# A change to a kernel

A Trainium2 kernel in raw Bass. Each change is traced through the code before it is run; then its result is given, and at the end why.

## The inputs

From the reference program:

~~~python
kernel_name = 'mk_xattn_ffn_d1_seqx_r8_09ea27'
~~~

The reference program's inputs, by name, type and shape:

~~~text
x: float32 [16, 64, 256]
ctx_2048: float32 [16, 64, 256]
L0_xattn_w: float32 [256]
L0_xattn_u: float32 [256]
L0_ffn_gate_w: float32 [256, 32]
L0_ffn_w_gate: float32 [32, 256, 96]
L0_ffn_w_up: float32 [32, 256, 96]
L0_ffn_w_down: float32 [32, 96, 256]
~~~

## The kernel

This version passes the check below. Parts that the changes do not touch are left out, as marked.

~~~python
from contextlib import ExitStack
import concourse.bass as bass
from concourse import mybir
F32 = mybir.dt.float32
F32R = mybir.dt.float32r
BF16 = mybir.dt.bfloat16
ALU = mybir.AluOpType
ACT = mybir.ActivationFunctionType
AX = mybir.AxisListType
P = 128
TOP = 8
EPS = 1e-5
START_MAX = -1e38
RESET = -2e38
NO_WEIGHT = -1e4
class Chain:
    def __init__(self, engine, sem):
        self.engine, self.sem, self.count, self.turn = engine, sem, 0, None
    def link(self, instruction):
        self.count += 1
        instruction.then_inc(self.sem, 1)
        at = self.count if self.turn is None else self.turn * self.per_turn + self.count
        self.engine.wait_ge(self.sem, at)
    def enter(self, turn, per_turn):
        self.turn, self.per_turn, self.entered = turn, per_turn, self.count
    def leave(self, turns):
        assert self.count - self.entered == self.per_turn, (self.count - self.entered, self.per_turn)
        self.count += (turns - 1) * self.per_turn
        self.turn = None
class Unit:
    def __init__(self, n, tile, tiles, slot, norms, capped):
        self.n, self.tile, self.tiles, self.slot = n, tile, tiles, slot
        self.first_norm, self.second_norm = norms or (None, None)
        self.capped = capped
def program(nc, x, ctx_in, decay, bonus, gate_w, w_gate, w_up, w_down, out):
    NB, S, C = x.shape
    E, _, INTER = w_gate.shape
    T = NB * S
    TILES = T // P
    HALF = T // 2
    HT = TILES // 2
    KT = C // P
    BPT = P // S
    NT = 2
    BK = NT * BPT * KT
    SP1 = S + 1
    CAP = 2 * (T * TOP // E)
    FT = E * INTER // P
    EG = 4
    GT = EG * INTER // P
    GF = EG * INTER
    GROUPS = E // EG
    assert GT * P == GF and CAP >= HALF and KT == 2 and GROUPS % 2 == 0
    PART = KT * GF
    assert PART == GT * C
# ... lines 56 to 61 left out
    with ExitStack() as stack:
        def sb(name, shape, dt=F32):
            return stack.enter_context(nc.sbuf_tensor(name, shape, dt))
        def sem(name):
            return stack.enter_context(nc.semaphore(name))
        ident = sb("ident", [P, P])
        ident_bf = sb("ident_bf", [P, P], BF16)
        ones_bf = sb("ones_bf", [P, P], BF16)
# ... lines 70 to 73 left out
        table_in, table_out = sb("table_in", [P, 1]), sb("table_out", [P, 1])
        neg_half = sb("neg_half", [P, HT])
        decay_sb = sb("decay_sb", [P, KT])
        bonus_sb = sb("bonus_sb", [P, KT])
# ... lines 78 to 81 left out
        x_sb = sb("x_sb", [P, TILES, C])
        ctx_sb = sb("ctx_sb", [P, HT, C])
        ctx_tile = sb("ctx_tile", [P, 1, C])
        x1 = sb("x1", [P, TILES, C])
        h_hi = sb("h_hi", [P, KT, T], F32R)
        h_lo = sb("h_lo", [P, KT, T], F32R)
        route = sb("route", [3 * E, T], BF16)
        counts = sb("counts", [P, E])
        def sets(name, shape, dt=F32):
            return [sb(f"{name}{i}", shape(n), dt) for i, n in enumerate((NT, NT, 1))]
        PAIRS = BPT * KT
        stats, mv = sets("stats", lambda n: [P, n, 6]), sets("mv", lambda n: [P, n, 2])
# ... lines 94 to 101 left out
        def route_sets(name, shape, dt=F32):
            return [sb(f"{name}{i}", shape(n), dt) for i, n in enumerate((HT, 1))]
        expd, replaced, rank, wts, rest = (
            route_sets(name, lambda n: [P, n, E]) for name in ("expd", "replaced", "rank", "wts", "rest"))
# ... lines 106 to 118 left out
        t_lo = [sb(f"t_lo{i}", [P, HALF], F32R) for i in range(2)]
        y_sb = sb("y_sb", [P, KT, HALF])
        bank = [stack.enter_context(nc.psum_tensor(f"bank{i}", [P, 512], F32)) for i in range(8)]
        y_ps, g_ps, u_ps, w_ps = bank[0:2], (bank[2], bank[6]), bank[3], bank[4]
        k_ps = [bank[0], bank[2], bank[5]]
        mixed_ps = k_ps
        v_ps = [bank[1], bank[3], bank[5][:, 256:512]]
        h_ps = [bank[1], bank[3], bank[7]]
        logits_ps = [bank[4][:, 0:HT * E], bank[7][:, 256:256 + E]]
        ranks_ps = [bank[4][:, 0:(HT + 1) * E], bank[7][:, 288:288 + 2 * E]]
        parts_ps = [bank[4][:, 256:512].bitcast(BF16), bank[7][:, 384:384 + P // 2].bitcast(BF16)]
        out_ps = (bank[5], bank[7])
        x_landed = [sem(f"x_landed{i}") for i in range(3)]
        ctx_landed, tile_landed = sem("ctx_landed"), sem("tile_landed")
        small_landed = sem("small_landed")
        raw_landed = [sem(f"raw_landed{i}") for i in range(2)]
        out_stored = sem("out_stored")
        pool_chain, dve_chain, act_chain = sem("pool_chain"), sem("dve_chain"), sem("act_chain")
        consts_ready, settled, tables_ready = sem("consts_ready"), sem("settled"), sem("tables_ready")
        silu_fetched = sem("silu_fetched")
        gate_hi_ready, gate_ready = sem("gate_hi_ready"), sem("gate_ready")
        var_ready, rstd_ready = sem("var_ready"), sem("rstd_ready")
        k_normed, k_turned, v_turned = sem("k_normed"), sem("k_turned"), sem("v_turned")
        k_ready, v_ready, steps_ready = sem("k_ready"), sem("v_ready"), sem("steps_ready")
        den_ready, inv_ready, e2v_ready = sem("den_ready"), sem("inv_ready"), sem("e2v_ready")
        expo_ready, fact_ready, mixed_ready, mixed_turned = sem("expo_ready"), sem("fact_ready"), sem("mixed_ready"), sem("mixed_turned")
        h_normed, h_turned, h_hi_ready, h_lo_ready = sem("h_normed"), sem("h_turned"), sem("h_hi_ready"), sem("h_lo_ready")
        logits_ready, max_ready, expd_ready = sem("logits_ready"), sem("max_ready"), sem("expd_ready")
        mask_ready, ranks_ready, parts_ready, parts_turned, route_ready = sem("mask_ready"), sem("ranks_ready"), sem("parts_ready"), sem("parts_turned"), sem("route_ready")
        ev_ready, h_lo_kept = sem("ev_ready"), sem("h_lo_kept")
        w_hi_ready, w_lo_ready = sem("w_hi_ready"), sem("w_lo_ready")
        w_turned, g_ready, u_ready, down_done = sem("w_turned"), sem("g_ready"), sem("u_ready"), sem("down_done")
        s_ready, t1_ready, t_ready, t_hi_ready, t_lo_ready = sem("s_ready"), sem("t1_ready"), sem("t_ready"), sem("t_hi_ready"), sem("t_lo_ready")
        y_done, y_copied, y_turned, out_ready = sem("y_done"), sem("y_copied"), sem("y_turned"), sem("out_ready")
        first_units = [Unit(n, NT * n, NT, n, (n, n + 3), False) for n in range(2)]
        LATER = HT
        def later(n):
            return Unit(n, n + 2, 1, 2, (n * 2, n * 2 + 1), True)
        early = Unit(2, HT, 1, 2, (2, 5), True)
        first_routed = Unit(0, 0, HT, 0, None, False)
        early_routed = Unit(1, HT, 1, 1, None, True)
        def later_routed(n):
            return Unit(n - 1, n + 2, 1, 1, None, True)
        ROUTED = 1 + LATER
        TURNS = GROUPS // 2
        STEPS = GROUPS * GT
        TURN_STEPS = 2 * GT
        def raw_parts(slot, part):
            r = raw[slot][:, part, :]
            if part < 2:
                return r.rearrange("p (e k i) -> p k e i", e=EG, k=KT)
            return r
        def split_view(w, slot, part):
            v = w[slot][:, part, :]
            if part < 2:
                return v.rearrange("p (k e i) -> p k e i", e=EG, k=KT)
            return v
        def up_weight(w, slot, part, k, j):
            at = k * GF + j * P
            return w[slot][:, part, at:at + P]
        def down_weight(w, slot, j, m):
            return w[slot][:, 2, j * C:(j + 1) * C].rearrange("p (c k) -> p k c", k=KT)[:, m, :]
        block = stack.enter_context(nc.Block())
        @block.sync
        def _(sp):
            for u in first_units:
                sp.dma_start(x_sb[:, u.tile:u.tile + NT, :], xt[:, u.tile:u.tile + NT, :]).then_inc(x_landed[u.n], 16)
            sp.dma_start(x_sb[:, HT:, :], xt[:, HT:, :]).then_inc(x_landed[2], 16)
            def load(slot, group):
                experts = bass.ds(group * EG, EG)
                for part, w in ((0, wg_dram), (1, wu_dram)):
                    sp.dma_start(raw[slot][:, part, :].rearrange("p (e n) -> p e n", e=EG),
                                 w[:, experts, :]).then_inc(raw_landed[slot], 16)
                sp.dma_start(raw[slot][:, 2, :].rearrange("p (n c) -> p n c", n=GT),
                             wd_dram[:, bass.ds(group * GT, GT), :]).then_inc(raw_landed[slot], 16)
            sp.dma_start(ctx_tile[:], ct[:, HT:HT + 1, :]).then_inc(tile_landed, 16)
            load(0, 0)
            load(1, 1)
            def load_context(n):
                sp.wait_ge(v_turned, n)
                sp.dma_start(ctx_tile[:], ct[:, bass.ds(n + 2, 1), :]).then_inc(tile_landed, 16)
            def reload(half, slot, it, group):
                done = it * 6 + (half * GROUPS + slot + 1) * 3
                sp.wait_ge(w_hi_ready, done)
                sp.wait_ge(w_lo_ready, done)
                load(slot, group)
            for half in range(2):
                with sp.Fori(0, TURNS - 1) as it:
                    if half == 0:
                        load_context(it + 3)
                    for slot in range(2):
                        reload(half, slot, it, it * 2 + (2 + slot))
                if half == 0:
                    for slot in range(2):
                        reload(half, slot, TURNS - 1, slot)
            for half in range(2):
                sp.wait_ge(out_ready, half + 1)
                tiles = slice(half * HT, (half + 1) * HT)
                sp.dma_start(ot[:, tiles, :], x1[:, tiles, :]).then_inc(out_stored, 16)
            sp.wait_ge(out_stored, 32)
        @block.gpsimd
        def _(pool):
            pool.sem_inc(t_lo_ready, 1)
            chain = Chain(pool, pool_chain)
            pool.memset(ident[:], 0.0)
            pool.memset(ident_bf[:], 0.0)
            pool.memset(expert3[:], 0.0)
            pool.memset(zeros_bf[:], 0.0)
            pool.memset(ones_bf[:], 1.0)
            chain.link(pool.memset(earlier[:], 1.0))
            pool.affine_select(out=ident[:], in_=ident[:], compare_op=ALU.not_equal, fill=1.0, base=0,
                               pattern=[[-1, P]], channel_multiplier=1).then_inc(consts_ready, 1)
            pool.affine_select(out=ident_bf[:], in_=ident_bf[:], compare_op=ALU.not_equal, fill=1.0, base=0,
                               pattern=[[-1, P]], channel_multiplier=1)
            pool.affine_select(out=earlier[:], in_=earlier[:], compare_op=ALU.is_gt, fill=0.0, base=0,
                               pattern=[[1, P]], channel_multiplier=-1)
            for part in range(3):
                chain.link(pool.affine_select(out=expert3[:], in_=expert3[:], compare_op=ALU.not_equal, fill=1.0,
                                              base=-part * E, pattern=[[-1, E]], channel_multiplier=1))
            pool.memset(neg_half[:], -0.5).then_inc(consts_ready, 1)
            def split_low(slot, part, group):
                pool.wait_ge(w_hi_ready, group * 3 + part + 1)
                if not isinstance(group, int) or group >= 2:
                    pool.wait_ge(down_done, (group - 1) * GT + 2)
                pool.tensor_tensor(split_view(wlo, slot, part), raw_parts(slot, part),
                                   split_view(whi, slot, part).bitcast(F32), ALU.subtract).then_inc(w_lo_ready, 1)
            pool.wait_ge(consts_ready, 2)
            def power(u, norm):
                pool.wait_ge(var_ready, norm + 1)
                pool.tensor_tensor(rstd[u.slot][:], var[u.slot][:], neg_half[:, 0:u.tiles], ALU.pow).then_inc(rstd_ready, 1)
            def state_values(u):
                pool.wait_ge(v_ready, u.n + 1)
                pool.wait_ge(steps_ready, u.n + 1)
                pool.tensor_tensor(ev2[u.slot][:], fact[u.slot][:, 3], vpad[u.slot][:], ALU.mult).then_inc(e2v_ready, 1)
            def new_values(u):
                pool.wait_ge(fact_ready, u.n + 1)
                pool.tensor_tensor(opad[u.slot][:, :, 1:], fact[u.slot][:, 0, :, 1:], vpad[u.slot][:, :, 1:],
                                   ALU.mult).then_inc(ev_ready, 1)
            def keep_low(u):
                pool.wait_ge(h_lo_ready, u.n + 1)
                pool.tensor_copy(h_lo[:, :, bass.ds(u.tile * P, P)], tile_lo[:].bitcast(F32)).then_inc(h_lo_kept, 1)
# ... lines 260 to 272 left out
            def product_low(n, k):
                pool.wait_ge(t_hi_ready, n + 2)
                pool.wait_ge(down_done, n + 1)
                pool.tensor_tensor(t_lo[k % 2][:], t_sb[:], t_hi[k % 2][:].bitcast(F32), ALU.subtract).then_inc(t_lo_ready, 1)
            def turn(half, it, front, back, final=False):
                for k in range(TURN_STEPS):
                    if front and k == 0:
                        power(front, front.first_norm)
                    product_low(it * TURN_STEPS + (half * STEPS + k), k)
                    if front and k == 5:
                        power(front, front.second_norm)
                    ahead = k // GT + 1
                    if ahead == 1 or not final:
                        split_low(ahead % 2, k % GT, it * 2 + (half * GROUPS + ahead))
                    if back and k == 0:
                        keep_low(back)
                    if front and k == 2:
                        state_values(front)
                        new_values(front)
# ... lines 292 to 294 left out
            with pool.Fori(0, TURNS - 1) as it:
                turn(1, it, None, None)
            turn(1, TURNS - 1, None, None, final=True)
        @block.scalar
        def _(act):
            act.dma_start(ctx_sb[:], ct[:, 0:HT, :]).then_inc(ctx_landed, 16)
            act.dma_start(decay_sb[:], decay.rearrange("(p k) -> p k", k=KT)).then_inc(small_landed, 16)
            act.dma_start(bonus_sb[:], bonus.rearrange("(p k) -> p k", k=KT)).then_inc(small_landed, 16)
            act.dma_start(gate_sb[:], gate_w.rearrange("(p k) e -> p k e", k=KT)).then_inc(small_landed, 16)
            act.wait_ge(small_landed, 48)
            nc.scalar.activation(gate_hi[:], gate_sb[:], ACT.Copy).then_inc(gate_hi_ready, 1)
            act.sem_inc(t_hi_ready, 1)
            act.sem_inc(silu_fetched, 1)
            chain = Chain(act, act_chain)
            def take(u, turned, at, pad, ready):
                act.wait_ge(turned, u.n + 1)
                to = pad[u.slot][:, :, 1:].rearrange("p (b k) s -> p k b s", k=KT)
                fr = at[u.slot][:, 0:KT * u.tiles * P].rearrange("p (k b s) -> p k b s", k=KT, s=S)
                nc.scalar.activation(to, fr, ACT.Copy).then_inc(ready, 1)
            def take_k(u):
                take(u, k_turned if u.slot < 2 else v_turned, k_ps, kpad, k_ready)
            def take_v(u):
                take(u, v_turned, v_ps, vpad, v_ready)
            def exps(u):
                act.wait_ge(expo_ready, u.n + 1)
                for pair, ready in ((1, steps_ready), (0, fact_ready)):
                    sign = 1.0
                    if u.slot < 2:
                        sign = -1.0
                        nc.scalar.activation(expo[u.slot][:, pair, :, 1:], diffs[u.slot][:, pair], ACT.Relu, scale=-1.0)
                        chain.link(nc.scalar.activation(expo[u.slot][:, pair + 2, :, 1:], diffs[u.slot][:, pair], ACT.Relu))
                    nc.scalar.activation(fact[u.slot][:, pair::2], expo[u.slot][:, pair::2], ACT.Exp, scale=sign).then_inc(ready, 1)
            def invert(u):
                act.wait_ge(den_ready, u.n + 1)
                inv = kpad[u.slot][:, :, 1:]
                chain.link(nc.scalar.activation(inv, diffs[u.slot][:, 1], ACT.Ln))
                nc.scalar.activation(inv, inv, ACT.Exp, scale=-1.0).then_inc(inv_ready, 1)
            def spread_experts():
                act.wait_ge(consts_ready, 2)
                nc.scalar.activation(spread[:], expert3[:, :, None].to_broadcast([3 * E, E, INTER]), ACT.Copy).then_inc(tables_ready, 1)
            def take_h(u):
                act.wait_ge(h_turned, u.n + 1)
                cols = u.tiles * P
                fr = h_ps[u.slot][:, 0:KT * cols].rearrange("p (k t) -> p k t", k=KT)
                if u.slot < 2:
                    at = u.tile * P
                    nc.scalar.activation(h_hi[:, :, at:at + cols], fr, ACT.Copy).then_inc(h_hi_ready, 1)
                else:
                    nc.scalar.activation(tile_hi[:], fr, ACT.Copy).then_inc(h_hi_ready, 1)
                    act.wait_ge(h_hi_ready, u.n + 1)
                    nc.scalar.activation(h_hi[:, :, bass.ds(u.tile * P, P)], tile_hi[:].bitcast(F32), ACT.Copy)
            def route_exps(u):
                act.wait_ge(max_ready, u.n + 1)
                for t in range(u.tiles):
                    last = nc.scalar.activation(expd[u.slot][:, t, :], logits_ps[u.slot][:, t * E:(t + 1) * E], ACT.Exp,
                                                bias=neg_max[u.slot][:, t:t + 1])
                last.then_inc(expd_ready, 1)
            def take_route(u):
                act.wait_ge(parts_turned, u.n + 1)
                cols = u.tiles * P
                fr = parts_ps[u.slot][0:3 * E, 0:cols]
                nc.scalar.activation(route[:, bass.ds(u.tile * P, cols)], fr, ACT.Copy).then_inc(route_ready, 1)
            def fetch_silu(n):
                act.wait_ge(silu_fetched, n + 1)
                nc.scalar.activation(table_out[:], table_in[:], ACT.Silu).then_inc(silu_fetched, 1)
            def split_high(slot, part, group):
                act.wait_ge(raw_landed[slot], group * 24 + (48 - slot * 24))
                if not isinstance(group, int) or group >= 2:
                    act.wait_ge(down_done, (group - 1) * GT + 2)
                nc.scalar.activation(split_view(whi, slot, part), raw_parts(slot, part), ACT.Copy).then_inc(w_hi_ready, 1)
            for stage in (take_k, take_v):
                for u in first_units:
# ... lines 367 to 381 left out
            def step(n, k, between=None):
                act.wait_ge(g_ready, n + 1)
                act.wait_ge(t1_ready, n + 1)
                nc.scalar.activation(s_sb[:], g_ps[k % 2][:], ACT.Silu).then_inc(s_ready, 1)
                if between:
                    between()
                act.wait_ge(t_ready, n + 2)
                act.wait_ge(down_done, n + 1)
                nc.scalar.activation(t_hi[k % 2][:], t_sb[:], ACT.Copy).then_inc(t_hi_ready, 1)
            def turn(half, it, front, back, routed, first_turn=False, final=False):
                def all_exps():
                    if back:
                        route_exps(routed)
                    if front:
                        exps(front)
                    fetch_silu(it * 2)
                beside = {2: all_exps}
                if first_turn:
                    beside[0] = lambda: take_route(first_routed)
                if half == 0 and not first_turn:
                    fetch_silu(it * 2 - 1)
                for k in range(TURN_STEPS):
                    step(it * TURN_STEPS + (half * STEPS + k), k, beside.get(k) if half == 0 else None)
                    if back and k == 0:
                        take_h(back)
                    if front and k == 1:
                        take_k(front)
                        take_v(front)
                    ahead = k // GT + 1
                    if ahead == 1 or not final:
                        split_high(ahead % 2, k % GT, it * 2 + (half * GROUPS + ahead))
                    if back and k == TURN_STEPS - 1:
                        take_route(routed)
            def take_y(half):
                act.wait_ge(y_done, half + 1)
                if half:
                    act.wait_ge(y_turned, half)
                nc.scalar.activation(y_sb[:, 0, :], y_ps[0][:], ACT.Copy).then_inc(y_copied, 1)
            turn(0, 0, later(3), later(2), later_routed(2), first_turn=True)
            with act.Fori(1, TURNS - 1) as it:
                turn(0, it, later(it + 3), later(it + 2), later_routed(it + 2))
            turn(0, TURNS - 1, None, later(TURNS + 1), later_routed(TURNS + 1))
            take_y(0)
            with act.Fori(0, TURNS - 1) as it:
                turn(1, it, None, None, None)
            turn(1, TURNS - 1, None, None, None, final=True)
            take_y(1)
        @block.tensor
        def _(pe):
            def turn_kv(u):
                if u is first_units[0]:
                    pe.wait_ge(consts_ready, 1)
                pe.wait_ge(k_normed, u.n + 1)
                if u.slot < 2:
                    context = ctx_sb[:, u.tile:u.tile + u.tiles, :]
                else:
                    pe.wait_ge(tile_landed, (u.n - 1) * 16)
                    if u is not early:
                        pe.wait_ge(h_normed, u.n)
                    context = ctx_tile[:]
                for to, src, turned in ((k_ps[u.slot], normed[u.slot][:], k_turned), (v_ps[u.slot], context, v_turned)):
                    if turned is v_turned and u.slot < 2:
                        pe.wait_ge(ctx_landed, 16)
                    for t in range(u.tiles):
                        rows = src[:, t, :].rearrange("p (c k) -> p k c", k=KT)
                        for k in range(KT):
                            at = (k * u.tiles + t) * P
                            last = nc.tensor.transpose(to[:, at:at + P], rows[:, k, :], ident[:])
                    last.then_inc(turned, 1)
            def turn_mixed(u):
                pe.wait_ge(mixed_ready, u.n + 1)
                for t in range(u.tiles):
                    for k in range(KT):
                        at = (t * KT + k) * P
                        last = nc.tensor.transpose(mixed_ps[u.slot][:, at:at + P],
                                                   mixed[u.slot][:, (k * u.tiles + t) * P:(k * u.tiles + t + 1) * P], ident[:])
                last.then_inc(mixed_turned, 1)
            def turn_h(u):
                pe.wait_ge(h_normed, u.n + 1)
                if u.slot == 2:
                    pe.wait_ge(route_ready, u.n - 1)
                for t in range(u.tiles):
                    rows = normed[u.slot][:, t, :].rearrange("p (c k) -> p k c", k=KT)
                    for k in range(KT):
                        at = (k * u.tiles + t) * P
                        last = nc.tensor.transpose(h_ps[u.slot][:, at:at + P], rows[:, k, :], ident[:])
                last.then_inc(h_turned, 1)
            def logits(u):
                if u is first_routed:
                    pe.wait_ge(gate_ready, 1)
                for t in range(u.tiles):
                    if t % NT == 0:
                        pe.wait_ge(h_hi_ready, u.n + (t // NT + 1 if u is first_routed else 2))
                        pe.wait_ge(h_lo_ready, u.n + (t // NT + 1 if u is first_routed else 2))
                    if u is first_routed:
                        cols = slice((u.tile + t) * P, (u.tile + t + 1) * P)
                        hi, lo = h_hi[:, :, cols], h_lo[:, :, cols]
                    else:
                        hi, lo = tile_hi[:], tile_lo[:]
                    terms = [(a, b, k) for k in range(KT) for a, b in ((hi, gate_hi), (hi, gate_lo), (lo, gate_hi))]
                    for n, (a, b, k) in enumerate(terms):
                        last = nc.tensor.matmul(logits_ps[u.slot][:, t * E:(t + 1) * E], a[:, k, :], b[:, k, :],
                                                start=(n == 0), stop=(n == len(terms) - 1))
                last.then_inc(logits_ready, 1)
            def ranks(u):
                pe.wait_ge(mask_ready, u.n + 1)
                if u is first_routed:
                    pe.wait_ge(consts_ready, 2)
                to = ranks_ps[u.slot]
                if u.capped:
                    for t in range(u.tiles):
                        for s in range(t + 1):
                            nc.tensor.matmul(to[:, t * E:(t + 1) * E], (earlier if s == t else ones_bf)[:], mask[u.slot][:, s, :],
                                             start=(s == 0), stop=(s == t))
                for s in range(u.tiles):
                    last = nc.tensor.matmul(to[:, u.tiles * E:(u.tiles + 1) * E], ones_bf[:], mask[u.slot][:, s, :],
                                            start=(s == 0), stop=(s == u.tiles - 1))
                last.then_inc(ranks_ready, 1)
            def turn_parts(u):
                pe.wait_ge(parts_ready, u.n + 1)
                to = parts_ps[u.slot]
                for t in range(u.tiles):
                    last = nc.tensor.transpose(to[0:3 * E, t * P:(t + 1) * P], parts[u.slot][:, t, :], ident_bf[:])
                last.then_inc(parts_turned, 1)
            def project(n, half, part, slot, j, odd, group):
                tokens = slice(half * HALF, (half + 1) * HALF)
                ps, ready = ((g_ps[odd], g_ready), (u_ps, u_ready))[part]
                if part == 1:
                    pe.wait_ge(t_ready, n + 1)
                elif not isinstance(n, int) or n >= 2:
                    pe.wait_ge(s_ready, n - 1)
                if j == 0:
                    pe.wait_ge(w_hi_ready, group * 3 + (part + 1))
                    pe.wait_ge(w_lo_ready, group * 3 + (part + 1))
                terms = [(w, h, k) for k in range(KT) for w, h in ((whi, h_hi), (whi, h_lo), (wlo, h_hi))]
                for i, (w, h, k) in enumerate(terms):
                    last = nc.tensor.matmul(ps[:], up_weight(w, slot, part, k, j), h[:, k, tokens],
                                            start=(i == 0), stop=(i == len(terms) - 1))
                last.then_inc(ready, 1)
            def weights(n, half, tile):
                pe.wait_ge(t1_ready, n + 1)
                nc.tensor.matmul(w_ps[:], spread[:].rearrange("p e i -> p (e i)")[:, bass.ds(tile * P, P)],
                                 route[:, half * HALF:(half + 1) * HALF], start=True, stop=True).then_inc(w_turned, 1)
            def down(n, slot, j, odd, group):
                if j == 0:
                    pe.wait_ge(w_hi_ready, group * 3 + 3)
                    pe.wait_ge(w_lo_ready, group * 3 + 3)
                pe.wait_ge(t_hi_ready, n + 2)
                for m in range(KT):
                    nc.tensor.matmul(y_ps[m][:], down_weight(whi, slot, j, m), t_hi[odd][:], start=False, stop=False)
                    nc.tensor.matmul(y_ps[m][:], down_weight(wlo, slot, j, m), t_hi[odd][:], start=False, stop=False)
                pe.wait_ge(t_lo_ready, n + 2)
                for m in range(KT):
                    last = nc.tensor.matmul(y_ps[m][:], down_weight(whi, slot, j, m), t_lo[odd][:], start=False, stop=False)
                last.then_inc(down_done, 1)
            def keep_clock(count):
                for i in range(count):
                    nc.tensor.matmul(bank[7][:], zeros_bf[:, 0:P], zeros_bf[:], start=(i == 0), stop=(i == count - 1))
            def start_sums():
                for m in range(KT):
                    nc.tensor.matmul(y_ps[m][:], zeros_bf[:, 0:P], zeros_bf[:], start=True, stop=False)
            def end_sums():
                for m in range(KT):
                    last = nc.tensor.matmul(y_ps[m][:], zeros_bf[:, 0:P], zeros_bf[:], start=False, stop=True)
                last.then_inc(y_done, 1)
            def turn_output(half):
                pe.wait_ge(y_copied, 2 * (half + 1))
                if half:
                    pe.wait_ge(out_ready, half)
                for t in range(HT):
                    to = out_ps[t // 2]
                    for k in range(KT):
                        at = ((t % 2) * KT + k) * P
                        last = nc.tensor.transpose(to[:, at:at + P], y_sb[:, k, t * P:(t + 1) * P], ident[:])
                last.then_inc(y_turned, 1)
            def turn(half, it, front, back, routed, first_turn=False, last_turn=False):
                for k in range(TURN_STEPS):
                    n = it * TURN_STEPS + (half * STEPS + k)
                    slot, j = k // GT, k % GT
                    if half or not first_turn or k:
                        project(n, half, 1, slot, j, k % 2, it * 2 + (half * GROUPS + slot))
                    if back and first_turn and k == 1:
                        turn_h(back)
                    if first_turn and k == 0:
                        pe.wait_ge(route_ready, ROUTED if half else 1)
                        if half == 0:
                            pe.wait_ge(tables_ready, 1)
                    weights(n, half, it * TURN_STEPS + k)
                    if front and k == 1:
                        turn_kv(front)
                    if back and k == 1:
                        logits(routed)
                    if back and k == 3:
                        ranks(routed)
                    if front and k == 5:
                        turn_mixed(front)
                    if back and k == 5:
                        turn_parts(routed)
                    if half == 0 and first_turn and k == 0:
                        keep_clock(5)
                    elif k < TURN_STEPS - 1 or not last_turn:
                        project(n + 1, half, 0, (k + 1) // GT % 2, (k + 1) % GT, (k + 1) % 2,
                                it * 2 + (half * GROUPS + (k + 1) // GT))
                    elif half == 0:
                        pe.wait_ge(h_lo_kept, LATER)
                        project(n + 1, 1, 0, 0, 0, 0, GROUPS)
                    if k > 0:
                        down(n - 1, (k - 1) // GT, (k - 1) % GT, (k - 1) % 2, it * 2 + (half * GROUPS + (k - 1) // GT))
                    elif not first_turn:
                        down(n - 1, 1, GT - 1, 1, None)
                    else:
                        if half:
                            turn_output(0)
                        start_sums()
                    if back and k == 0 and not first_turn:
                        turn_h(back)
            pe.sem_inc(down_done, 2)
# ... lines 599 to 617 left out
            with pe.Fori(1, TURNS - 1) as it:
                turn(0, it, later(it + 3), later(it + 2), later_routed(it + 2))
            turn(0, TURNS - 1, None, later(TURNS + 1), later_routed(TURNS + 1), last_turn=True)
            down(STEPS - 1, 1, GT - 1, 1, None)
            end_sums()
            turn(1, 0, None, None, None, first_turn=True)
            with pe.Fori(1, TURNS - 1) as it:
                turn(1, it, None, None, None)
            turn(1, TURNS - 1, None, None, None, last_turn=True)
            down(2 * STEPS - 1, 1, GT - 1, 1, None)
            end_sums()
            turn_output(1)
        @block.vector
        def _(dve):
# ... lines 632 to 643 left out
            def settle():
                dve.sem_inc(settled, 1)
            def link_settled(instruction):
                chain.link(instruction)
                settle()
            def norm_stats(u, src):
                for t in range(u.tiles):
                    last = nc.vector.bn_stats(stats[u.slot][:, t, :], src[:, u.tile + t, :])
                link_settled(last)
                for t in range(u.tiles):
                    last = nc.vector.bn_aggr(mv[u.slot][:, t, :], stats[u.slot][:, t, :])
                link(last)
                nc.vector.tensor_scalar(var[u.slot][:], mv[u.slot][:, :, 1], EPS, None, ALU.add).then_inc(var_ready, 1)
            def norm_apply(u, src, ready, norm):
                dve.wait_ge(rstd_ready, norm + 1)
                for t in range(u.tiles):
                    last = nc.vector.tensor_scalar(normed[u.slot][:, t, :], src[:, u.tile + t, :], mv[u.slot][:, t, 0:1],
                                                   rstd[u.slot][:, t:t + 1], ALU.subtract, ALU.mult)
                last.then_inc(ready, 1)
            def stats_x(u):
                dve.wait_ge(x_landed[u.slot], 16)
                norm_stats(u, x_sb)
            def norm_x(u):
                norm_apply(u, x_sb, k_normed, u.first_norm)
            def tables():
                dve.wait_ge(small_landed, 48)
                dve.wait_ge(gate_hi_ready, 1)
                nc.vector.tensor_tensor(gate_lo[:], gate_sb[:], gate_hi[:].bitcast(F32), ALU.subtract).then_inc(gate_ready, 1)
                by = decays[:].rearrange("p (b k) s -> p b k s", k=KT)
                for k in range(KT):
                    nc.vector.tensor_scalar(by[:, :, k, 1:], by[:, :, k, 1:], decay_sb[:, k:k + 1], None, ALU.add)
                link(nc.vector.memset(decays[:, :, 0:1], RESET))
            def flat(a):
                return a.rearrange("p b s -> p (b s)")
# ... lines 678 to 697 left out
            def state_q(u):
                dve.wait_ge(steps_ready, u.n + 1)
                e, a2, a, e2 = (fact[u.slot][:, q] for q in range(4))
                den = diffs[u.slot][:, 1]
                link(nc.vector.tensor_tensor_scan(flat(state[u.slot][:, 1]), flat(a2), flat(e2), 0.0, ALU.mult, ALU.add))
                dve.wait_ge(fact_ready, u.n + 1)
                link(nc.vector.tensor_tensor(den, a[:, :, 1:], state[u.slot][:, 1, :, 0:S], ALU.mult))
                last = nc.vector.tensor_tensor(den, den, e[:, :, 1:], ALU.add)
                if u.slot < 2:
                    last.then_inc(den_ready, 1)
                else:
                    link(last)
            def invert(u):
                nc.vector.reciprocal(diffs[u.slot][:, 1], diffs[u.slot][:, 1])
            def state_p(u):
                _, a2, a, _ = (fact[u.slot][:, q] for q in range(4))
                num = diffs[u.slot][:, 0]
                dve.wait_ge(e2v_ready, u.n + 1)
                link(nc.vector.tensor_tensor_scan(flat(state[u.slot][:, 0]), flat(a2), flat(ev2[u.slot][:]), 0.0, ALU.mult, ALU.add))
                link(nc.vector.tensor_tensor(num, a[:, :, 1:], state[u.slot][:, 0, :, 0:S], ALU.mult))
            def mix(u):
                dve.wait_ge(ev_ready, u.n + 1)
                num, den = (diffs[u.slot][:, q] for q in range(2))
                link(nc.vector.tensor_tensor(num, num, opad[u.slot][:, :, 1:], ALU.add))
                if u.slot < 2:
                    dve.wait_ge(inv_ready, u.n + 1)
                    r, near = kpad[u.slot][:, :, 1:], vpad[u.slot][:, :, 1:]
                    link(nc.vector.tensor_tensor(near, den, r, ALU.mult))
                    link(nc.vector.scalar_tensor_tensor(out=den, in0=near, scalar=2.0, in1=r, op0=ALU.subtract, op1=ALU.mult))
                by_token = lambda v: v.rearrange("p (b k) s -> p b k s", k=KT)
                y = mixed[u.slot][:].rearrange("p (k b s) -> p b k s", k=KT, s=S)
                nc.vector.tensor_tensor(y, by_token(num), by_token(den), ALU.mult).then_inc(mixed_ready, 1)
            def add_mixed(u):
                dve.wait_ge(mixed_turned, u.n + 1)
                for t in range(u.tiles):
                    y = mixed_ps[u.slot][:, t * C:(t + 1) * C].rearrange("p (k c) -> p c k", k=KT)
                    last = nc.vector.tensor_tensor(x1[:, u.tile + t, :].rearrange("p (c k) -> p c k", k=KT),
                                                   x_sb[:, u.tile + t, :].rearrange("p (c k) -> p c k", k=KT), y,
                                                   ALU.subtract if u.slot < 2 else ALU.add)
                link_settled(last)
                norm_stats(u, x1)
            def norm_h(u):
                norm_apply(u, x1, h_normed, u.second_norm)
            def h_low(u):
                dve.wait_ge(h_hi_ready, u.n + 1)
                cols = slice(u.tile * P, (u.tile + u.tiles) * P) if u.slot < 2 else None
                fr = h_ps[u.slot][:, 0:KT * u.tiles * P].rearrange("p (k t) -> p k t", k=KT)
                hi, lo = (h_hi[:, :, cols], h_lo[:, :, cols]) if u.slot < 2 else (tile_hi[:], tile_lo[:])
                nc.vector.tensor_tensor(lo, fr, hi.bitcast(F32), ALU.subtract).then_inc(h_lo_ready, 1)
            def largest(u):
                dve.wait_ge(logits_ready, u.n + 1)
                n = slice(0, u.tiles)
                lg = logits_ps[u.slot][:, 0:u.tiles * E].rearrange("p (n e) -> p n e", e=E)
                nc.vector.tensor_reduce(neg_max[u.slot][:, n], lg, AX.X, ALU.max, negate=True).then_inc(max_ready, 1)
            def choose(u):
                dve.wait_ge(expd_ready, u.n + 1)
                settle()
                n = slice(0, u.tiles)
                for t in range(u.tiles):
                    last = nc.vector.max(top[u.slot][:, t, :], expd[u.slot][:, t, :])
# ... lines 758 to 770 left out
            def weigh(u):
                dve.wait_ge(ranks_ready, u.n + 1)
                s, n = u.slot, slice(0, u.tiles)
                if u.capped:
                    for t in range(u.tiles):
                        last = nc.vector.tensor_tensor(rank[s][:, t, :], ranks_ps[s][:, t * E:(t + 1) * E], counts[:], ALU.add)
                    link(last)
                    link(nc.vector.scalar_tensor_tensor(out=wts[s][:, n, :], in0=rank[s][:, n, :], scalar=float(CAP),
                                                        in1=wts[s][:, n, :], op0=ALU.is_lt, op1=ALU.mult))
                link(nc.vector.tensor_tensor(counts[:], counts[:], ranks_ps[s][:, u.tiles * E:(u.tiles + 1) * E], ALU.add))
                part = [parts[s][:, n, i * E:(i + 1) * E] for i in range(3)]
                link(nc.vector.tensor_copy(part[0], wts[s][:, n, :]))
# ... lines 783 to 809 left out
            weigh(first_routed)
            mix(early)
            def step(n, k):
                dve.wait_ge(w_turned, n + 1)
                dve.wait_ge(s_ready, n + 1)
                dve.wait_ge(t_ready, n + 1)
                nc.vector.tensor_tensor(t1_sb[:], w_ps[:], s_sb[:], ALU.mult).then_inc(t1_ready, 1)
                dve.wait_ge(t1_ready, n + 2)
                dve.wait_ge(u_ready, n + 1)
                dve.wait_ge(t_hi_ready, n + 1)
                dve.wait_ge(t_lo_ready, n + 1)
                nc.vector.tensor_tensor(t_sb[:], u_ps[:], t1_sb[:], ALU.mult).then_inc(t_ready, 1)
            def turn(half, it, front, back, routed, first_turn=False):
                beside = {0: [(stats_x, front), (h_low, back), (norm_x, front)],
                          1: [(largest, routed), (exponents, front)], 2: [(choose, routed), (state_q, front)],
                          3: [(invert, front), (state_p, front)], 4: [(mix, front), (weigh, routed)], 5: [(add_mixed, front), (norm_h, front)]}
                if first_turn:
                    beside[0] = [(add_mixed, early), (norm_h, early)] + beside[0]
                for k in range(TURN_STEPS):
                    step(it * TURN_STEPS + (half * STEPS + k), k)
                    for stage, u in beside.get(k, []):
                        if u:
                            stage(u)
            LINKS = 22
            def take_y(half):
                dve.wait_ge(y_done, half + 1)
                if half:
                    dve.wait_ge(y_turned, half)
                nc.vector.tensor_copy(y_sb[:, 1, :], y_ps[1][:]).then_inc(y_copied, 1)
            def add_output(half):
                dve.wait_ge(y_turned, half + 1)
                for t in range(HT):
                    at = half * HT + t
                    y = out_ps[t // 2][:, (t % 2) * C:(t % 2 + 1) * C].rearrange("p (k c) -> p c k", k=KT)
                    rows = x1[:, at, :].rearrange("p (c k) -> p c k", k=KT)
                    last = nc.vector.tensor_tensor(rows, rows, y, ALU.add)
                last.then_inc(out_ready, 1)
            turn(0, 0, later(3), later(2), later_routed(2), first_turn=True)
            with dve.Fori(0, TURNS - 2) as again:
                chain.enter(again, LINKS)
                turn(0, again + 1, later(again + 4), later(again + 3), later_routed(again + 3))
            chain.leave(TURNS - 2)
            turn(0, TURNS - 1, None, later(TURNS + 1), later_routed(TURNS + 1))
            take_y(0)
            turn(1, 0, None, None, None)
            add_output(0)
            with dve.Fori(1, TURNS) as it:
                turn(1, it, None, None, None)
            take_y(1)
            add_output(1)
_INS = ['x', 'ctx_2048', 'L0_xattn_w', 'L0_xattn_u', 'L0_ffn_gate_w', 'L0_ffn_w_gate', 'L0_ffn_w_up', 'L0_ffn_w_down']
_OUTS = [((16, 64, 256), 'float32')]
def kernel(**inputs):
    import numpy as _np
    import concourse.bacc as _bacc
    from concourse import mybir as _mybir
    from concourse.bass_utils import run_bass_kernel_spmd as _run
    nc = _bacc.Bacc("TRN2", target_bir_lowering=False, num_devices=1)
    arrays, args = {}, []
    for name in _INS:
        a = _np.ascontiguousarray(inputs[name])
        arrays[f"in_{name}_dram"] = a
        args.append(nc.dram_tensor(f"in_{name}_dram", a.shape, _mybir.dt.from_np(a.dtype), kind="ExternalInput").ap())
    for i, (shape, dtype) in enumerate(_OUTS):
        dt = _mybir.dt.from_np(_np.dtype(dtype))
        args.append(nc.dram_tensor(f"out_{i}_dram", shape, dt, kind="ExternalOutput").ap())
# ... lines 876 to 880 left out
~~~

## The check

Each version is built for the chip and then run in the instruction-level simulator with its race detector on. The run must end, and the outputs must be finite and agree with the reference within bounds. A version can fail by a data race, a semaphore race, a deadlock, NaN or inf, wrong values, a read of memory that it has not written, or a refusal by the build. The simulator fills memory that was never written with NaN and refuses most reads of bytes that still belong to an earlier tile.

## Change 1, to the kernel above

~~~diff
--- before.py
+++ after.py
@@ -211,11 +211,11 @@
                 if half == 0:
                     for slot in range(2):
                         reload(half, slot, TURNS - 1, slot)
-            for half in range(2):
-                sp.wait_ge(out_ready, half + 1)
-                tiles = slice(half * HT, (half + 1) * HT)
+            for quarter in range(4):
+                sp.wait_ge(out_ready, quarter + 1)
+                tiles = slice(quarter * NT, (quarter + 1) * NT)
                 sp.dma_start(ot[:, tiles, :], x1[:, tiles, :]).then_inc(out_stored, 16)
-            sp.wait_ge(out_stored, 32)
+            sp.wait_ge(out_stored, 64)
         @block.gpsimd
         def _(pool):
             pool.sem_inc(t_lo_ready, 1)
@@ -415,8 +415,10 @@
             def take_y(half):
                 act.wait_ge(y_done, half + 1)
                 if half:
-                    act.wait_ge(y_turned, half)
-                nc.scalar.activation(y_sb[:, 0, :], y_ps[0][:], ACT.Copy).then_inc(y_copied, 1)
+                    act.wait_ge(y_turned, 2)
+                for q in range(2):
+                    cols = slice(q * NT * P, (q + 1) * NT * P)
+                    nc.scalar.activation(y_sb[:, 0, cols], y_ps[0][:, cols], ACT.Copy).then_inc(y_copied, 1)
             turn(0, 0, later(3), later(2), later_routed(2), first_turn=True)
             with act.Fori(1, TURNS - 1) as it:
                 turn(0, it, later(it + 3), later(it + 2), later_routed(it + 2))
@@ -545,19 +547,22 @@
                     last = nc.tensor.matmul(y_ps[m][:], zeros_bf[:, 0:P], zeros_bf[:], start=False, stop=True)
                 last.then_inc(y_done, 1)
             def turn_output(half):
-                pe.wait_ge(y_copied, 2 * (half + 1))
                 if half:
-                    pe.wait_ge(out_ready, half)
-                for t in range(HT):
-                    to = out_ps[t // 2]
-                    for k in range(KT):
-                        at = ((t % 2) * KT + k) * P
-                        last = nc.tensor.transpose(to[:, at:at + P], y_sb[:, k, t * P:(t + 1) * P], ident[:])
-                last.then_inc(y_turned, 1)
+                    pe.wait_ge(out_ready, 2)
+                for q in range(2):
+                    pe.wait_ge(y_copied, half * 4 + (q + 1) * 2)
+                    for t in range(NT):
+                        for k in range(KT):
+                            at, token = (t * KT + k) * P, (q * NT + t) * P
+                            last = nc.tensor.transpose(out_ps[q][:, at:at + P], y_sb[:, k, token:token + P], ident[:])
+                    last.then_inc(y_turned, 1)
             def turn(half, it, front, back, routed, first_turn=False, last_turn=False):
                 for k in range(TURN_STEPS):
                     n = it * TURN_STEPS + (half * STEPS + k)
                     slot, j = k // GT, k % GT
+                    final = half == 1 and last_turn and k == TURN_STEPS - 1
+                    if final:
+                        weights(n, half, it * TURN_STEPS + k)
                     if half or not first_turn or k:
                         project(n, half, 1, slot, j, k % 2, it * 2 + (half * GROUPS + slot))
                     if back and first_turn and k == 1:
@@ -566,7 +571,8 @@
                         pe.wait_ge(route_ready, ROUTED if half else 1)
                         if half == 0:
                             pe.wait_ge(tables_ready, 1)
-                    weights(n, half, it * TURN_STEPS + k)
+                    if not final:
+                        weights(n, half, it * TURN_STEPS + k)
                     if front and k == 1:
                         turn_kv(front)
                     if back and k == 1:
@@ -834,16 +840,18 @@
             def take_y(half):
                 dve.wait_ge(y_done, half + 1)
                 if half:
-                    dve.wait_ge(y_turned, half)
-                nc.vector.tensor_copy(y_sb[:, 1, :], y_ps[1][:]).then_inc(y_copied, 1)
+                    dve.wait_ge(y_turned, 2)
+                for q in range(2):
+                    cols = slice(q * NT * P, (q + 1) * NT * P)
+                    nc.vector.tensor_copy(y_sb[:, 1, cols], y_ps[1][:, cols]).then_inc(y_copied, 1)
             def add_output(half):
-                dve.wait_ge(y_turned, half + 1)
-                for t in range(HT):
-                    at = half * HT + t
-                    y = out_ps[t // 2][:, (t % 2) * C:(t % 2 + 1) * C].rearrange("p (k c) -> p c k", k=KT)
-                    rows = x1[:, at, :].rearrange("p (c k) -> p c k", k=KT)
-                    last = nc.vector.tensor_tensor(rows, rows, y, ALU.add)
-                last.then_inc(out_ready, 1)
+                for q in range(2):
+                    dve.wait_ge(y_turned, half * 2 + q + 1)
+                    for t in range(NT):
+                        y = out_ps[q][:, t * C:(t + 1) * C].rearrange("p (k c) -> p c k", k=KT)
+                        rows = x1[:, half * HT + q * NT + t, :].rearrange("p (c k) -> p c k", k=KT)
+                        last = nc.vector.tensor_tensor(rows, rows, y, ALU.add)
+                    last.then_inc(out_ready, 1)
             turn(0, 0, later(3), later(2), later_routed(2), first_turn=True)
             with dve.Fori(0, TURNS - 2) as again:
                 chain.enter(again, LINKS)
~~~

### Trace

1. Diff by hunk.
- SP: the output loop becomes four DMAs of `NT` = 2 tiles each, waiting `out_ready` 1..4, with a final `out_stored` wait of 64.
- ACT `take_y`: the copy `y_ps[0]` (bank 0) to `y_sb[:, 0]` becomes two copies of 256 columns, each adding 1 to `y_copied`. The half-1 wait on `y_turned` becomes 2.
- PE `turn_output`: two groups, each behind `y_copied`, each adding 1 to `y_turned`. Half 1 waits `out_ready` 2. Targets are `out_ps[q]`, banks 5 and 7.
- PE `turn`: on the last step of half 1, `weights` (bank 4) comes before the `u_ps` projection (bank 3).
- DVE `take_y`: two copies of `y_ps[1]` (bank 1) to `y_sb[:, 1]`, each adding 1 to `y_copied`.
- DVE `add_output`: two groups behind `y_turned`, each adding 1 to `out_ready`.

2. Shapes. The output is 16 x 64 x 256, so T = 1024, TILES = 8, HT = 4, HALF = 512, KT = 2. For q = 0 and 1, `cols` is 0:256 and 256:512, which together cover the 512 fp32 columns of one bank. In `turn_output`, `token` is (q * 2 + t) * 128: 0, 128, 256, 384. `at` is (t * 2 + k) * 128, at most 384, and ends at column 512. The old code used `out_ps[t // 2]` with the same offset, so the layout is unchanged. `add_output` reads `t * C`, 0 or 256, and rows `half * 4 + q * 2 + t`, covering tiles 0..7 once each. Values and bounds agree.

3. SP drain. `out_ready` is incremented only by DVE: 1, 2 in half 0 and 3, 4 in half 1. SP's quarter 0 waits 1 and stores x1 tiles 0:2, which the first group wrote. Each increment is attached to the last add of a group. ScalarE/VectorE queues are strict FIFO per the Trainium skill's page on PSUM, so the group's earlier add completes before the last. Quarter 3 waits 4 and stores tiles 6:8. DVE meanwhile writes other tiles. Four DMAs give 64, the full total, so the final wait names all four. Nothing is left hanging there.

4. `y_turned`. PE alone increments it: 1, 2, then 3, 4. DVE `add_output(0)` waits 1 and 2; half 1 waits 3 and 4. Both `take_y(1)` copies wait 2, meaning all half-0 transposes have read `y_sb` before it is overwritten. Closed by `act.wait_ge(y_turned, 2)` and its DVE twin.

5. Banks during overlap. While PE writes `out_ps[1]` (bank 7), DVE may read `out_ps[0]` (bank 5). These are different banks, so they do not collide. Half 1's PE writes to bank 5 follow `pe.wait_ge(out_ready, 2)`, after both half-0 groups were read. ACT reads bank 0 and DVE bank 1 in `take_y`, again apart. The narrower copies are fp32 PSUM reads into SBUF, legal for both engines.

6. Could `start_sums` overwrite y_ps before the copies end? It follows `turn_output(0)`, whose q = 1 group waits `y_copied` 0 * 4 + 2 * 2 = 4. Four is every increment of half 0: two from ACT and two from DVE. So both banks have been read. This is ordered.

7. The moved `weights`. On the last step n, it waits `t1_ready` n + 1. DVE's step n - 1 issues t1 with `w_ps` and `s_sb`, and that increment means its read of bank 4 is complete. Its inputs are w_turned n, issued by PE in the previous step, and `s_ready` n, which needs g_ready n and t1_ready n, also earlier. Hence no cycle through the later `u_ps` projection. `project(..., part 1)` still waits `t_ready` n + 1 before bank 3. DVE step n needs `w_turned` n + 1 and `u_ready` n + 1, both still produced once. At k = TURN_STEPS - 1 with half 1, `if not final` suppresses the second call, so the count remains one per step. No deadlock arises.

8. Now the first wait in `turn_output`: which increments can make `y_copied` reach 2? In half 0 the increments are ACT q0 (A0), ACT q1 (A1), DVE q0 (D0) and DVE q1 (D1). The q = 0 group needs A0 and D0, because for k = 0 and 1 it reads `y_sb[:, 0, token:...]` and `y_sb[:, 1, token:...]`. Its wait is `pe.wait_ge(y_copied, 2)`.
ACT order is A0 then A1, and DVE order is D0 then D1. What orders A1 after D0? ACT's `take_y` has only `act.wait_ge(y_done, half + 1)` before the loop, with nothing between its two copies. DVE has the same shape. Thus {A0, A1} is a legal way to reach 2, with D0 unfinished; {D0, D1} is another, with A0 unfinished. The engines are independent processors per the Trainium skill's architecture page, so equal-looking durations give no ordering.

9. Does an earlier dependency close it? Both sides start from `y_done`, but DVE may be late or early after its step, and PE's `y_done` wait does not bind the two copies to each other. In the original code, each engine added one and PE waited for two, so the set was unique. With two each, the value 2 no longer names a unique pair. On the bad schedule, PE reads columns 0:256 of `y_sb[:, 1]` while DVE writes them.

10. Half 1: PE waits 4 + 2 = 6. All four half-0 increments are in, and again A0 + A1 or D0 + D1 can supply the next two, since `y_turned` 2 and `y_done` 2 release both engines without order between their copies. The same ambiguity recurs. The q = 1 waits of 4 and 8 are totals and sound.

11. Weighing. The arithmetic, banks, moved `weights` and SP store hold. The one fault is the shared counter `y_copied` at thresholds 2 and 6, reached by different sets of increments from two engines. In the simulator's timing the copies are likely to alternate, so wrong values or NaN are unlikely to show first. The underlying byte conflict on `y_sb` is a consequence of the ambiguous wait, so a data race is the second candidate. The omitted lines cannot order copies whose full bodies are printed. The forecast is a semaphore race, met at `turn_output(0)`, q = 0.

Verdict before the run: it fails with a semaphore race (chance of passing: 4 in 100).

### Result

The version failed with a semaphore race.

~~~text
SemaphoreRace: PE (I-1821) waits for semaphore $159 y_copied >= 2, which can be met by DVE (I-3060) (incremented it to 1), DVE (I-3061) (incremented it to 2) and also by Activation (I-864) (incremented it to 3), Activation (I-865) (incremented it to 4): on hardware the wait may pass after either.
~~~

## Trying a fix

Step 8 found it: DVE I-3060 and I-3061 (D0, D1) or Activation I-864 and I-865 (A0, A1) can satisfy PE I-1821's `y_copied` >= 2. Each quarter needs its own count; separate semaphores also cure the half 1 wait for 6, noted in step 10.

~~~diff
--- before.py
+++ after.py
@@ -150,5 +150,6 @@
         w_turned, g_ready, u_ready, down_done = sem("w_turned"), sem("g_ready"), sem("u_ready"), sem("down_done")
         s_ready, t1_ready, t_ready, t_hi_ready, t_lo_ready = sem("s_ready"), sem("t1_ready"), sem("t_ready"), sem("t_hi_ready"), sem("t_lo_ready")
-        y_done, y_copied, y_turned, out_ready = sem("y_done"), sem("y_copied"), sem("y_turned"), sem("out_ready")
+        y_done, y_turned, out_ready = sem("y_done"), sem("y_turned"), sem("out_ready")
+        y_copied = [sem(f"y_copied{q}") for q in range(2)]
         first_units = [Unit(n, NT * n, NT, n, (n, n + 3), False) for n in range(2)]
         LATER = HT
@@ -419,5 +420,5 @@
                 for q in range(2):
                     cols = slice(q * NT * P, (q + 1) * NT * P)
-                    nc.scalar.activation(y_sb[:, 0, cols], y_ps[0][:, cols], ACT.Copy).then_inc(y_copied, 1)
+                    nc.scalar.activation(y_sb[:, 0, cols], y_ps[0][:, cols], ACT.Copy).then_inc(y_copied[q], 1)
             turn(0, 0, later(3), later(2), later_routed(2), first_turn=True)
             with act.Fori(1, TURNS - 1) as it:
@@ -551,5 +552,5 @@
                     pe.wait_ge(out_ready, 2)
                 for q in range(2):
-                    pe.wait_ge(y_copied, half * 4 + (q + 1) * 2)
+                    pe.wait_ge(y_copied[q], 2 * (half + 1))
                     for t in range(NT):
                         for k in range(KT):
@@ -844,5 +845,5 @@
                 for q in range(2):
                     cols = slice(q * NT * P, (q + 1) * NT * P)
-                    nc.vector.tensor_copy(y_sb[:, 1, cols], y_ps[1][:, cols]).then_inc(y_copied, 1)
+                    nc.vector.tensor_copy(y_sb[:, 1, cols], y_ps[1][:, cols]).then_inc(y_copied[q], 1)
             def add_output(half):
                 for q in range(2):
~~~

For each q, half 0 supplies exactly one ACT and one DVE increment, so 2 names that pair. Half 1 adds two after both engines wait for `y_turned` 2, which follows the first PE waits, so 4 is the total. One extra semaphore is needed, with likely room. `start_sums` still follows both quarter waits. A hidden fault in the new `out_ready` counts or moved `weights` is the remaining risk, judged small. Chance of passing: 92 in 100.

The patched version passed the check.

The pass confirms that the pairwise counts are accepted, and with them the forecast that the extra semaphore fits. The patch cures the fault: for each `q`, 2 and then 4 are totals of one ACT and one DVE copy per half. It gives up no overlap of the change and costs one more semaphore. The try's "Each quarter needs its own count" is stricter than the rule: one semaphore per engine, with a wait on each, would also name the two copies. The moved `weights` and the quartered stores passed together with it, so neither is proven alone; the patched version was not run on a chip.

## Why change 1 failed

The message says that the wait may pass after either engine's increments. The rule behind it, for increments of 1 as here, is that an increment which a wait for at least a count did not count is safe only when it is ordered after the wait, or after the increments that the wait counted. The two increments of one engine are ordered after neither with respect to the other engine's. In the original kernel each engine added one per half, so 2 and 4 were full totals.

A chip would be harmed too. The Trainium skill's architecture page says engines run in parallel and synchronise only through semaphores, so PE could read half-copied columns of `y_sb`. The wrong output itself was not run.

The trace in hindsight. Step 8 decided it. The message names both pairs: {D0, D1} could meet the wait, and {A0, A1} could meet it as well.

Step 11 expects that "the copies are likely to alternate", but in the simulated run both DVE increments came before both of Activation's. The bytes left unprotected in that order are columns 0:256 of `y_sb[:, 0]`; the end of step 9 describes only the other order, with `y_sb[:, 1]`. The other recounted values hold: `out_stored` 64, `y_turned` 1 to 4, `out_ready` 1 to 4.

Step 9 speaks of "PE's `y_done` wait", but PE only increments `y_done`, in `end_sums`; ACT and DVE wait for it. Its conclusion stands. Step 10's threshold 6 was not reported by a run. The patched version keeps the moved `weights` and the quartered stores, so steps 3 and 7 stand in the simulator.

To carry over. When work by two engines that share one semaphore is cut into pieces, check each partial threshold for which increments can reach it. The pieces are named by a value that needs every increment that can have been made by then, by a separate semaphore per engine with a wait on each, or by a separate semaphore per piece whose wait counts every engine's increment. A partial threshold is also sound where the increments that it does not count are ordered after the wait or after the ones that it counts.
